# A change to a kernel

A Trainium2 kernel in Tile for eight cores. Each change is traced through the code before it is run; then its result is given, and at the end why.

## The inputs

From the reference program:

~~~python
kernel_name = 'mk_macaron_d1_jaxref_r8_df00b2'
~~~

The reference program's inputs, by name, type and shape, before any split over the cores:

~~~text
L0_attn_x: bfloat16 [4, 512, 128]
L0_attn_Wq: bfloat16 [128, 128]
L0_attn_Wk: bfloat16 [128, 128]
L0_attn_Wv: bfloat16 [128, 128]
L0_ffn_ln1_g: bfloat16 [128]
L0_ffn_ln1_b: bfloat16 [128]
L0_ffn_ln2_g: bfloat16 [128]
L0_ffn_ln2_b: bfloat16 [128]
L0_ffn_wq: bfloat16 [128, 128]
L0_ffn_bq: bfloat16 [128]
L0_ffn_wk: bfloat16 [128, 128]
L0_ffn_bk: bfloat16 [128]
L0_ffn_wv: bfloat16 [128, 128]
L0_ffn_bv: bfloat16 [128]
L0_ffn_wo: bfloat16 [128, 128]
L0_ffn_bo: bfloat16 [128]
L0_ffn_gate_w: bfloat16 [128, 8]
L0_ffn_gate_b: bfloat16 [8]
L0_ffn_w1: bfloat16 [8, 128, 512]
L0_ffn_b1: bfloat16 [8, 512]
L0_ffn_w2: bfloat16 [8, 512, 128]
L0_ffn_b2: bfloat16 [8, 128]
~~~

## The kernel

This version passes the check below.

~~~python
import math
import concourse.bass as bass
from concourse import mybir
from concourse.libnrt import (
    TRN2_NUM_CORES_PER_NODE as NODE,
    PhysicalAddress,
    get_dma_mask_from_physical,
    logical_to_physical_core_id,
)
from concourse.kernels.custom_comms.operand import DstId, remote_transfer
F32 = mybir.dt.float32
F16 = mybir.dt.float16
BF = mybir.dt.bfloat16
I32 = mybir.dt.int32
U32 = mybir.dt.uint32
A = mybir.ActivationFunctionType
O = mybir.AluOpType
X = mybir.AxisListType.X
EPS = 1e-5
SH = 0.25
NEG = -30000.0
C1 = 35.0
ISQ8 = 1.0 / math.sqrt(8.0)
ISQ128 = 1.0 / math.sqrt(128.0)
NE = 8
def input_shard_spec():
    return {"L0_attn_x": (("core_a", "core_b"), None, None)}
def _arms(tc, engines):
    for arm in tc.SwitchCoreId(engines, n=2 * NODE):
        yield arm, arm.logical % 8
def _send(cc, arm, rank, sem, src, dst, n_eng):
    base = arm.logical - arm.logical % 8
    pd = logical_to_physical_core_id(base + rank, arm.node_id_4, trn_type="TRN2")
    m = get_dma_mask_from_physical(arm.pa.phys, pd)
    es = [e for e in range(16) if m >> e & 1][:n_eng]
    assert len(es) == n_eng
    pa = PhysicalAddress.from_phys(pd)
    cc.remote_dma_fused(
        [
            remote_transfer(
                dst_ids=[DstId(rid=pa.rid, pnc=pa.pnc)],
                dma_engine_mask=sum(1 << e for e in es),
                remote_sem=sem.sem,
                src=src,
                dst=dst,
            )
        ]
    )
QC = [0, 2, 3]
QN = [128, 64, 64]
class Kern:
    def __init__(self, tc, ins, out, cp, wp, ps_s, ps_m, ps_v):
        self.tc, self.nc, self.ins, self.out = tc, tc.nc, ins, out
        self.cp, self.wp, self.ps_s, self.ps_m, self.ps_v = cp, wp, ps_s, ps_m, ps_v
    def mps(self, shape, dt=F32):
        return self.ps_m.tile(shape, dt, tag="m", name="m")
    def load(self):
        nc, tc, cp, ins = self.nc, self.tc, self.cp, self.ins
        p = lambda n: ins["L0_ffn_" + n]
        w = {n: cp.tile([128, 128], BF, name=n) for n in ("wk", "wq", "wv", "wo", "Wq", "Wk", "Wv")}
        self.w = w
        self.vb = cp.tile([128, 8], BF, name="vb")
        self.gw = cp.tile([128, 8], BF, name="gw")
        self.row = cp.tile([1, 8 * 128 + 128 + 8], BF, name="row")
        o = 0
        self.b1b = [cp.tile([128, 2048], BF, name=f"b1b{i}") for i in range(2)]
        self.b2r, o = self.row[:, o : o + 1024], o + 1024
        self.bor, o = self.row[:, o : o + 128], o + 128
        self.gbr = self.row[:, o : o + 8]
        self.w1 = [cp.tile([128, 4, 512], BF, name=f"w1{i}") for i in range(2)]
        self.w2 = cp.tile([128, 8, 4, 128], BF, name="w2")
        one = lambda ap: ap.rearrange("(o n) -> o n", o=1)
        col = lambda eng, i, n: eng.dma_start(out=self.vb[:, i : i + 1], in_=p(n)[:].rearrange("(p o) -> p o", o=1))
        self.xb = [cp.tile([128, 128], BF, name=f"xb{i}") for i in range(2)]
        self.xb23 = cp.tile([128, 2, 128], BF, name="xb23")
        xd = ins["L0_attn_x"]
        S, C, G = nc.sync, nc.scalar, nc.gpsimd
        col(C, 0, "ln1_g")
        col(C, 1, "ln1_b")
        col(C, 4, "bq")
        nc.scalar.preload_act_table_set("natural_log_exp_and_others")
        for arm, r in _arms(tc, [mybir.EngineType.SP]):
            h = r & 1
            S.dma_start(out=self.xb[0][:], in_=xd[0, h * 128 : h * 128 + 128, :])
            S.dma_start(out=self.xb[1][:], in_=xd[0, 128 - h * 128 : 256 - h * 128, :])
            for k in range(2):
                hh = h ^ k
                S.dma_start(
                    out=self.xb23[64 * k : 64 * k + 64, :, :],
                    in_=xd[0, 256:512, :].rearrange("(t s p) f -> s p t f", t=2, s=2)[hh],
                )
        for n in ("wq", "wk", "wv"):
            S.dma_start(out=w[n][:], in_=p(n)[:, :])
        col(S, 2, "ln2_g")
        col(S, 3, "ln2_b")
        for i in range(2):
            S.dma_start(out=self.w1[i][:], in_=p("w1")[4 * i : 4 * i + 4, :, :].rearrange("e h f -> h e f"))
            S.dma_start(out=self.b1b[i][:], in_=one(p("b1")[4 * i : 4 * i + 4, :].flatten()).to_broadcast([128, 2048]))
        S.dma_start(out=w["wo"][:], in_=p("wo")[:, :])
        col(S, 5, "bv")
        S.dma_start(out=self.bor, in_=one(p("bo")[:]))
        S.dma_start(out=self.gw[:], in_=p("gate_w")[:, :])
        S.dma_start(out=self.gbr, in_=one(p("gate_b")[:]))
        S.dma_start(out=self.w2[:], in_=p("w2")[:, :, :].rearrange("e (p c) h -> p e c h", c=4))
        S.dma_start(out=self.b2r, in_=one(p("b2")[:, :].flatten()))
        for n in ("Wq", "Wk", "Wv"):
            S.dma_start(out=w[n][:], in_=ins["L0_attn_" + n][:, :])
    def consts(self):
        nc, tc, cp = self.nc, self.tc, self.cp
        G, V = nc.gpsimd, nc.vector
        self.warm = cp.tile([128, 512], F16, name="warm")
        V.memset(self.warm[:], 0.0)
        self.eps = cp.tile([128, 2], F32, name="epst")
        V.memset(self.eps[:, 0:1], EPS)
        V.memset(self.eps[:, 1:2], EPS * EPS)
        self.mc1 = cp.tile([128, 1], F32, name="mc1")
        V.memset(self.mc1[:], -C1)
        self.mh2 = cp.tile([128, 4], F32, name="mh2")
        V.memset(self.mh2[:], -0.5)
        self.one1 = cp.tile([1, 128], F16, name="one1")
        V.memset(self.one1[:], 1.0)
        self.onesh = cp.tile([1, 128], F16, name="onesh")
        V.memset(self.onesh[:], 1.0 / (128.0 * SH))
        self.R = cp.tile([128, 72], F32, name="R")
        V.memset(self.R[:], 1.0)
        self.vaug = [[cp.tile([128, 8, 2, 9], F16, name=f"vaug{f}{c}") for c in range(4)] for f in range(2)]
        self.vaug2 = [cp.tile([128, 129], F16, name=f"vaug2{c}") for c in range(4)]
        for c in range(4):
            V.memset(self.vaug[0][c][:], 1.0)
        self.ident = cp.tile([128, 128], F16, name="ident")
        G.memset(self.ident[:], 1.0)
        G.affine_select(out=self.ident[:], in_=self.ident[:], compare_op=O.is_equal, fill=0.0, base=0, pattern=[[-1, 128]], channel_multiplier=1)
        mk = cp.tile([128, 4, 4], F32, name="mk")
        G.memset(mk[:], ISQ8)
        G.affine_select(out=mk[:], in_=mk[:], compare_op=O.is_ge, fill=0.0, base=0, pattern=[[-8, 4], [-32, 4]], channel_multiplier=1)
        G.affine_select(out=mk[:], in_=mk[:], compare_op=O.is_ge, fill=0.0, base=7, pattern=[[8, 4], [32, 4]], channel_multiplier=-1)
        self.mj = cp.tile([128, 4], F32, name="mj")
        self.vec = cp.tile([128, 6], F32, name="vec")
        self.g1, self.b1, self.g2, self.b2, self.bq, self.bv = (self.vec[:, i : i + 1] for i in range(6))
        V.tensor_reduce(self.mj[:], mk[:], axis=X, op=O.add)
    def consts1(self):
        G = self.nc.gpsimd
        G.tensor_copy(self.vec[:, 0:2], self.vb[:, 0:2])
        G.tensor_copy(self.vec[:, 4:5], self.vb[:, 4:5])
    def consts2(self):
        nc, tc, cp = self.nc, self.tc, self.cp
        G, V = nc.gpsimd, nc.vector
        G.tensor_copy(self.vec[:, 2:4], self.vb[:, 2:4])
        self.identb = cp.tile([128, 128], BF, name="identb")
        G.tensor_copy(self.identb[:], self.ident[:])
        self.ii = cp.tile([128, 64], F16, name="ii")
        G.tensor_tensor(self.ii[:], self.ident[:, 0:64], self.ident[:, 64:128], op=O.add)
        self.iot = cp.tile([128, 8], F32, name="iot")
        G.iota(self.iot[:], pattern=[[1, 8]], base=0, channel_multiplier=0, allow_small_or_imprecise_dtypes=True)
        self.iot2 = cp.tile([128, 4], F32, name="iot2")
        for i in range(2):
            G.tensor_copy(self.iot2[64 * i : 64 * i + 64, :], self.iot[64 * i : 64 * i + 64, i::2])
        self.mask1 = cp.tile([128, 128], F16, name="mask1")
        G.memset(self.mask1[:], 0.0)
        G.affine_select(out=self.mask1[:], in_=self.mask1[:], compare_op=O.is_ge, fill=NEG, base=0, pattern=[[1, 128]], channel_multiplier=-1)
        self.mask0 = cp.tile([128, 2, 2, 128], F16, name="mask0")
        for i in range(2):
            G.tensor_copy(self.mask0[:, i, i, :], self.mask1[:])
        for arm, r in _arms(tc, [mybir.EngineType.Pool]):
            h = r & 1
            G.memset(self.mask0[:, 0, 1, :], NEG if h else 0.0)
            G.memset(self.mask0[:, 1, 0, :], 0.0 if h else NEG)
            if h:
                G.memset(self.mask1[0:64, 64:128], NEG)
                G.memset(self.mask1[64:128, 0:64], 0.0)
        for c in range(4):
            G.memset(self.vaug2[c][:], 1.0)
            G.memset(self.vaug[1][c][:], 1.0)
    def warm_up(self, k):
        for _ in range(k):
            self.nc.tensor.matmul(self.V[:], lhsT=self.warm[:, 0:128], rhs=self.warm[:], start=True, stop=True, skip_group_check=True)
    def fill(self, src, k):
        for _ in range(k):
            self.nc.tensor.matmul(self.V[:, 432:512], lhsT=self.warm[:, 0:128], rhs=src, start=False, stop=False, skip_group_check=True)
    def prep_attn2(self):
        nc, cp = self.nc, self.cp
        t = self.mps([128, 2, 128], BF)
        nc.tensor.transpose(t[:, 0, :], self.w["Wq"][:], self.identb[:])
        nc.tensor.transpose(t[:, 1, :], self.w["Wk"][:], self.identb[:])
        wt = cp.tile([128, 2, 128], BF, name="wqkT")
        nc.vector.tensor_copy(wt[:], t[:])
        a = self.mps([128, 128])
        nc.tensor.matmul(a[:], lhsT=wt[:, 0, :], rhs=wt[:, 1, :], start=True, stop=True)
        self.A2 = cp.tile([128, 128], F16, name="A2")
        nc.vector.tensor_scalar(self.A2[:], a[:], ISQ128, None, op0=O.mult)
    def prep_out(self):
        nc, cp = self.nc, self.cp
        b = self.mps([1, 128])
        nc.tensor.matmul(b[:], lhsT=self.vb[:, 5:6], rhs=self.w["wo"][:], start=True, stop=False)
        nc.tensor.matmul(b[:], lhsT=self.one1[:, 0:1], rhs=self.bor, start=False, stop=True)
        self.bo2 = cp.tile([1, 128], F16, name="bo2")
        nc.vector.tensor_copy(self.bo2[:], b[:])
        t = self.mps([64, 2, 128])
        self.identp = cp.tile([128, 2, 8, 8], BF, name="identp")
        nc.gpsimd.tensor_copy(self.identp[:], self.identb[:].rearrange("p (a h d) -> p h a d", h=2, d=8))
        for hp in range(2):
            nc.tensor.matmul(t[:, hp, :], lhsT=self.identp[:, hp, :, :].rearrange("p a d -> p (a d)"), rhs=self.w["wo"][:], start=True, stop=True)
        self.wop = cp.tile([64, 2, 128], BF, name="wop")
        nc.vector.tensor_copy(self.wop[:], t[:])
    def prep_moe(self):
        nc, cp = self.nc, self.cp
        d = cp.tile([128, 1], F32, name="dcol")
        nc.gpsimd.tensor_scalar(d[:], self.b2, 1.0 / SH, None, op0=O.mult)
        nc.gpsimd.tensor_tensor(d[:], d[:], self.g2, op=O.subtract)
        nc.gpsimd.tensor_scalar(d[:], d[:], 1.0 / 128.0, None, op0=O.mult)
        D = cp.tile([128, 128], F16, name="Dm")
        nc.gpsimd.tensor_scalar(D[:], self.ident[:], self.g2, d[:], op0=O.mult, op1=O.add)
        self.W1 = [cp.tile([128, 512], F16, name=f"W1s{e}") for e in range(8)]
        self.GW = cp.tile([128, 8], F16, name="GWs")
        for e in range(8):
            c = self.mps([128, 512])
            nc.tensor.matmul(c[:], lhsT=D[:], rhs=self.w1[e // 4][:, e % 4, :], start=True, stop=True)
            nc.vector.scalar_tensor_tensor(self.W1[e][:], self.b1b[e // 4][:, e % 4 * 512 : e % 4 * 512 + 512], 1.0 / (128.0 * SH), c[:], op0=O.mult, op1=O.add)
            yield
        g = self.mps([128, 8])
        nc.tensor.matmul(g[:], lhsT=D[:], rhs=self.gw[:], start=True, stop=False)
        nc.tensor.matmul(g[:], lhsT=self.onesh[:], rhs=self.gbr, start=False, stop=True)
        nc.vector.tensor_copy(self.GW[:], g[:])
        self.prep_attn2()
        self.prep_out()
        yield
    def stats(self, mv, src, n=128):
        nc = self.nc
        st = self.wp.tile([128, 6], F32, tag="st", name="st", bufs=6)
        nc.vector.bn_stats(st[0:n], src)
        nc.vector.bn_aggr(mv, st[0:n])
    def rstd(self, out, var, n=128, k=1, double=False, act=True):
        nc = self.nc
        l = self.wp.tile([128, 4], F32, tag="ln", name="ln", bufs=8)[0:n, 0:k]
        if act:
            bias = self.eps[0:n, 1:2] if double else self.eps[0:n, 0:1]
            nc.scalar.activation(l, var, A.Ln, scale=1.0 + EPS if double else 1.0, bias=bias)
            nc.scalar.activation(out, l, A.Exp, scale=-0.5)
        else:
            if double:
                nc.vector.tensor_scalar(l, var, 1.0 + EPS, EPS * EPS, op0=O.mult, op1=O.add)
            else:
                nc.vector.tensor_scalar(l, var, EPS, None, op0=O.add)
            nc.gpsimd.tensor_tensor(out, l, self.mh2[0:n, 0:k], op=O.pow)
    def new_ffn(self, f, xs):
        cp = self.cp
        s = type("S", (), {})()
        s.f, s.xs = f, xs
        s.kT = [cp.tile([128, 128], F16, name=f"kT{f}{c}") for c in range(4)]
        s.Q = [cp.tile([128, 4, QN[t]], F16, name=f"Q{f}{t}") for t in range(3)]
        s.h0 = [cp.tile([QN[t], 128], F32, name=f"h0{f}{t}") for t in range(3)]
        s.started = [False] * 3
        s.st = {}
        return s
    def front_stats(self, s, cs, act):
        k = len(cs)
        mv = self.cp.tile([128, k, 2], F32, name=f"mvf{s.f}{cs[0]}")
        r = self.cp.tile([128, k], F32, name=f"rf{s.f}{cs[0]}")
        r0 = self.cp.tile([128, k], F32, name=f"r0f{s.f}{cs[0]}")
        for i, c in enumerate(cs):
            self.stats(mv[:, i, :], s.xs[c])
            s.st[c] = (mv[:, i, 0:1], r[:, i : i + 1], r0[:, i : i + 1])
        self.rstd(r[:], mv[:, :, 1], k=k, double=True, act=act)
        self.rstd(r0[:], mv[:, :, 1], k=k, act=act)
    def front(self, s, c, act):
        nc, wp = self.nc, self.wp
        x = s.xs[c]
        mu, r1, r0 = s.st[c]
        xn = wp.tile([128, 128], F16, tag="xnf", name="xnf")
        nc.vector.tensor_scalar(xn[:], x, mu, r1, op0=O.subtract, op1=O.mult)
        tp = self.mps([128, 128], F16)
        nc.tensor.transpose(tp[:], xn[:], self.ident[:])
        self.fill(xn[:, 0:80], self.ff)
        hnT = wp.tile([128, 128], F16, tag="hnT", name="hnT", bufs=3)
        if act:
            nc.scalar.activation(hnT[:], tp[:], A.Identity, scale=self.g1, bias=self.b1)
        else:
            nc.vector.tensor_scalar(hnT[:], tp[:], self.g1, self.b1, op0=O.mult, op1=O.add)
        qt = QC.index(c) if c in QC else None
        n = QN[qt] if qt is not None else 0
        kq = self.mps([128, 2, 128])
        if n:
            nc.tensor.matmul(kq[:, 0, 0:n], lhsT=self.w["wq"][:], rhs=hnT[:, 0:n], start=True, stop=True)
        nc.tensor.matmul(kq[:, 1, :], lhsT=self.w["wk"][:], rhs=hnT[:], start=True, stop=True)
        if n:
            nc.vector.scalar_tensor_tensor(
                s.Q[qt][:], kq[:, 0, 0:n].unsqueeze(1).to_broadcast([128, 4, n]), self.bq,
                self.mj[:].unsqueeze(2).to_broadcast([128, 4, n]), op0=O.add, op1=O.mult,
            )
        if act:
            nc.scalar.copy(s.kT[c][:], kq[:, 1, :])
        else:
            nc.vector.tensor_copy(s.kT[c][:], kq[:, 1, :])
        v = self.mps([128, 128])
        nc.tensor.matmul(v[:], lhsT=hnT[:], rhs=self.w["wv"][:], start=True, stop=True)
        self.fill(hnT[:, 0:80], self.ff)
        nc.vector.tensor_copy(self.vaug[s.f][c][:, :, :, 0:8], v[:].rearrange("p (a h d) -> p a h d", h=2, d=8))
        if n:
            nc.gpsimd.tensor_scalar(s.h0[qt][:], x[0:n], mu[0:n], r0[0:n], op0=O.subtract, op1=O.mult)
    def exp_step(self, s, qt, cs, gp):
        nc, wp = self.nc, self.wp
        n = QN[qt]
        pv = self.pv[qt]
        if not s.started[qt]:
            s.started[qt] = True
            nc.vector.memset(pv, 0.0)
        S = self.ps_s.tile([128, 2, len(cs), 4 * n], F32, tag="S", name="S")
        for i, c in enumerate(cs):
            for gg in range(2):
                rows = slice(32 * (2 * gp + gg), 32 * (2 * gp + gg) + 32)
                nc.tensor.matmul(S[:, gg, i, :], lhsT=s.kT[c][rows, :], rhs=s.Q[qt][rows, :, :].rearrange("p j q -> p (j q)"), start=True, stop=True)
        P = wp.tile([128, 2, len(cs), 4 * n], BF, tag="P", name="P", bufs=6)
        nc.scalar.activation(P[:].rearrange("p g c q -> p (g c q)"), S[:].rearrange("p g c q -> p (g c q)"), A.Exp, bias=self.mc1[:])
        for gg in range(2):
            for i, c in enumerate(cs):
                va = self.vaug[s.f][c][:].rearrange("p a h e -> p a (h e)")
                for a in range(2):
                    pr = 4 * gp + 2 * gg + a
                    if n == 128:
                        for hp in range(2):
                            j = 2 * a + hp
                            nc.tensor.matmul(pv[:, pr, 9 * hp : 9 * hp + 9], lhsT=P[:, gg, i, j * 128 : j * 128 + 128], rhs=va[:, pr, 8 * hp : 8 * hp + 9], start=False, stop=False, skip_group_check=True)
                    else:
                        nc.tensor.matmul(pv[:, pr, :], lhsT=P[:, gg, i, a * 128 : a * 128 + 128], rhs=va[:, pr, 0:17], start=False, stop=False, skip_group_check=True)
        self.fill(P[:, 0, 0, 0:80], self.keep)
    def steps(self, s, qt, cs):
        k = 128 // QN[qt]
        cs = list(cs)
        for i in range(0, len(cs), k):
            for gp in (0, 1):
                self.exp_step(s, qt, cs[i : i + k], gp)
                yield
    def tail(self, s, qt, dst, act, n_act):
        nc, wp = self.nc, self.wp
        n = QN[qt]
        pv = self.pv[qt]
        c0 = s.f * 32 + (0, 16, 24)[qt]
        pr = self.mps([128, 128])
        if n == 128:
            rec = self.R[:, c0 : c0 + 16].rearrange("p (a h) -> p a h", h=2)
            nc.vector.reciprocal(rec, pv[:, :, 8:10])
            on = wp.tile([128, 8, 2, 8], F16, tag="on", name="on")
            nc.vector.tensor_tensor(on[:], pv[:].rearrange("p a (h e) -> p a h e", h=2)[:, :, :, 0:8], rec.unsqueeze(3).to_broadcast([128, 8, 2, 8]), op=O.mult)
            tp = self.mps([128, 128], F16)
            nc.tensor.transpose(tp[:], on[:].rearrange("p a h d -> p (a h d)"), self.ident[:])
            oT = wp.tile([128, 128], F16, tag="oT", name="oT")
            nc.vector.tensor_copy(oT[:], tp[:])
            nc.tensor.matmul(pr[:], lhsT=self.one1[:], rhs=self.bo2[:], start=True, stop=False)
            nc.tensor.matmul(pr[:], lhsT=oT[:], rhs=self.w["wo"][:], start=False, stop=True)
        else:
            rec = self.R[:, c0 : c0 + 8]
            nc.vector.reciprocal(rec, pv[:, :, 8])
            on = wp.tile([128, 8, 8], F16, tag="on6", name="on6")
            for hp in range(2):
                h = slice(64 * hp, 64 * hp + 64)
                nc.vector.tensor_tensor(on[h], pv[h, :, 9 * hp : 9 * hp + 8], rec[h].unsqueeze(2).to_broadcast([64, 8, 8]), op=O.mult)
            tp = self.mps([64, 128], F16)
            nc.tensor.transpose(tp[:], on[:].rearrange("p a d -> p (a d)"), self.ident[:])
            oT = wp.tile([64, 128], F16, tag="oT6", name="oT6")
            nc.vector.tensor_copy(oT[:], tp[:])
            nc.tensor.matmul(pr[0:n], lhsT=self.one1[:, 0:n], rhs=self.bo2[:], start=True, stop=False)
            for hp in range(2):
                nc.tensor.matmul(pr[0:n], lhsT=oT[:, 64 * hp : 64 * hp + 64], rhs=self.wop[:, hp, :], start=False, stop=(hp == 1))
        xff = wp.tile([128, 128], F32, tag="xff", name="xff")
        nc.vector.tensor_tensor(xff[0:n], pr[0:n], s.h0[qt][:], op=O.add)
        yield
        mv = wp.tile([128, 2], F32, tag="mv2", name="mv2")
        self.stats(mv[0:n], xff[0:n], n)
        r2 = wp.tile([128, 1], F32, tag="r2", name="r2")
        self.rstd(r2[0:n], mv[0:n, 1:2], n=n, act=act)
        xn2 = wp.tile([128, 128], F16, tag="xn2", name="xn2")
        nc.vector.tensor_scalar(xn2[0:n], xff[0:n], mv[0:n, 0:1], r2[0:n], op0=O.subtract, op1=O.mult)
        tp2 = self.mps([128, 128], F16)
        nc.tensor.transpose(tp2[:, 0:n], xn2[0:n], self.ident[0:n, 0:n])
        xsT = wp.tile([128, 128], F16, tag="xsT", name="xsT")
        rp = 128 // n
        nc.vector.tensor_scalar(xsT[:].rearrange("p (r q) -> p r q", r=rp), tp2[:, 0:n].unsqueeze(1).to_broadcast([128, rp, n]), SH, None, op0=O.add)
        yield
        eb = rp
        mids = {}
        def mid(e0):
            m = self.mps([128, eb, 4, n])
            for i in range(eb):
                for c in range(4):
                    nc.tensor.matmul(m[:, i, c, :], lhsT=self.W1[e0 + i][:, c::4], rhs=xsT[:, 0:n], start=True, stop=True)
            mids[e0] = m
        lg = self.mps([128, 8])
        nc.tensor.matmul(lg[:], lhsT=xsT[:], rhs=self.GW[:], start=True, stop=True)
        mid(0)
        lgs = wp.tile([128, 8], F32, tag="lgs", name="lgs")
        nc.vector.tensor_copy(lgs[:], lg[:])
        mx = wp.tile([128, 8], F32, tag="mx", name="mx")
        nc.vector.max(mx[:], lgs[:])
        ix = wp.tile([128, 8], U32, tag="ix", name="ix")
        nc.vector.max_index(ix[:], mx[:], lgs[:])
        ixf = wp.tile([128, 1], F32, tag="ixf", name="ixf")
        nc.gpsimd.tensor_copy(ixf[:], ix[:, 0:1])
        mh = wp.tile([128, 8], F32, tag="mh", name="mh")
        iot = self.iot if rp == 1 else self.iot2
        nc.gpsimd.tensor_scalar(mh[:, 0 : 8 // rp], iot[:], ixf[:], 0.5, op0=O.is_equal, op1=O.mult)
        base = wp.tile([128, 128], F32, tag="base", name="base", bufs=4)
        nc.vector.scalar_tensor_tensor(base[0:n], xff[0:n], 0.5, s.xs[QC[qt]][0:n], op0=O.mult, op1=O.add)
        acc = base if rp == 1 else None
        yield
        for e0 in range(0, 8, eb):
            m = mids[e0]
            mr = wp.tile([128, eb, 4, n], F16, tag="mr%d" % n, name="mr", bufs=3)
            k = e0 // eb
            if (k + 1) * n_act // (8 // eb) > k * n_act // (8 // eb):
                nc.scalar.activation(mr[:], m[:], A.Relu)
            else:
                nc.vector.tensor_scalar(mr[:], m[:], 0.0, None, op0=O.max)
            if e0 + eb < 8:
                mid(e0 + eb)
            y = self.mps([128, 128])
            for c in range(-1, 4):
                for i in range(eb):
                    e = e0 + i
                    yo = y[i * n : i * n + n, :]
                    if c < 0:
                        nc.tensor.matmul(yo, lhsT=self.one1[:, 0:n], rhs=self.b2r[:, e * 128 : e * 128 + 128], start=True, stop=False)
                    else:
                        nc.tensor.matmul(yo, lhsT=mr[:, i, c, :], rhs=self.w2[:, e, c, :], start=False, stop=(c == 3))
            last = e0 + eb == 8
            if last and rp == 1:
                nxt = dst
            elif last:
                nxt = wp.tile([128, 128], F16, tag="acc6", name="acc6")[:]
            else:
                nxt = wp.tile([128, 128], F32, tag="acc", name="acc", bufs=4)[:]
            mk = mh[:, e0 // eb : e0 // eb + 1]
            if acc is None:
                nc.vector.tensor_scalar(nxt, y[:], mk, None, op0=O.mult)
            else:
                nc.vector.scalar_tensor_tensor(nxt, y[:], mk, acc[:] if e0 == 0 else acc, op0=O.mult, op1=O.add)
            acc = nxt
            yield
        if rp == 2:
            cm = self.mps([64, 128])
            nc.tensor.matmul(cm[:], lhsT=self.ii[:], rhs=acc, start=True, stop=True)
            nc.vector.tensor_tensor(dst, cm[:], base[0:n], op=O.add)
            yield
    def attn2(self, ph, act):
        nc, wp = self.nc, self.wp
        x1 = self.x1
        cs = ([0, 1], [2], [3])[ph]
        for c in cs:
            mv = wp.tile([128, 2], F32, tag="mvf", name="mvf", bufs=4)
            r = wp.tile([128, 1], F32, tag="r1f", name="r1f", bufs=4)
            self.stats(mv[:], x1[c][:])
            self.rstd(r[:], mv[:, 1:2], act=act)
            xn = wp.tile([128, 128], F16, tag="xnf", name="xnf")
            nc.vector.tensor_scalar(xn[:], x1[c][:], mv[:, 0:1], r[:], op0=O.subtract, op1=O.mult)
            tp = self.mps([128, 128], F16)
            nc.tensor.transpose(tp[:], xn[:], self.ident[:])
            nc.vector.tensor_copy(self.xT[c][:], tp[:])
            yield
        nq = 128 * len(cs)
        GT = wp.tile([128, 256], F16, tag="GT", name="GT")
        for i, c in enumerate(cs):
            g = self.mps([128, 128])
            nc.tensor.matmul(g[:], lhsT=self.A2[:], rhs=self.xT[c][:], start=True, stop=True)
            nc.vector.tensor_copy(GT[:, i * 128 : i * 128 + 128], g[:])
        ks = list(range(cs[-1] + 1))
        S = self.mps([128, len(ks), nq])
        if ph == 0:
            nc.tensor.matmul(S[:].rearrange("p a b -> p (a b)"), lhsT=self.ident[:], rhs=self.mask0[:].rearrange("p a b q -> p (a b q)"), start=True, stop=False, skip_group_check=True)
            for k in ks:
                nc.tensor.matmul(S[:, k, :], lhsT=self.xT[k][:], rhs=GT[:, 0:nq], start=False, stop=True, skip_group_check=True)
        else:
            for k in ks:
                last = k == cs[0]
                if last:
                    nc.tensor.matmul(S[:, k, :], lhsT=self.ident[:], rhs=self.mask1[:], start=True, stop=False)
                nc.tensor.matmul(S[:, k, :], lhsT=self.xT[k][:], rhs=GT[:, 0:nq], start=not last, stop=True)
        for c in cs:
            v = self.mps([128, 128])
            nc.tensor.matmul(v[:], lhsT=self.xT[c][:], rhs=self.w["Wv"][:], start=True, stop=True)
            nc.vector.tensor_copy(self.vaug2[c][:, 0:128], v[:])
        P = wp.tile([128, 4, 128], BF, tag="P2", name="P2")
        P = P[:].rearrange("p a b -> p (a b)")[:, 0 : len(ks) * nq].rearrange("p (k q) -> p k q", k=len(ks))
        nc.scalar.activation(P, S[:], A.Exp)
        yield
        for i, c in enumerate(cs):
            o = self.mps([128, 129])
            for k in ks:
                nc.tensor.matmul(o[:], lhsT=P[:, k, i * 128 : i * 128 + 128], rhs=self.vaug2[k][:], start=(k == 0), stop=(k == ks[-1]))
            rec = self.R[:, 64 + c : 65 + c]
            nc.vector.reciprocal(rec, o[:, 128:129])
            nc.vector.scalar_tensor_tensor(self.x2[c][:], o[:, 0:128], rec, x1[c][:], op0=O.mult, op1=O.add)
            yield
    def forward(self):
        nc, tc, cp = self.nc, self.tc, self.cp
        self.x1 = [cp.tile([128, 128], F32, name=f"x1{c}") for c in range(4)]
        self.x2 = [cp.tile([128, 128], F32, name=f"x2{c}") for c in range(4)]
        self.xT = [cp.tile([128, 128], F16, name=f"xT{c}") for c in range(4)]
        res = [cp.tile([QN[t], 128], BF, name=f"res{t}") for t in range(3)]
        allr = [cp.tile([QN[t], 8, 128], BF, name=f"allr{t}") for t in range(3)]
        x1 = self.x1
        xdst = [x1[1][:], x1[2][64:128, :], x1[3][64:128, :]]
        self.V = self.ps_v.tile([128, 512], F32, name="V")
        self.pv = [
            self.V[:, 0:160].rearrange("p (a e) -> p a e", e=20),
            self.V[:, 160:296].rearrange("p (a e) -> p a e", e=17),
            self.V[:, 296:432].rearrange("p (a e) -> p a e", e=17),
        ]
        self.keep, self.ff = 0, 8
        self.warm_up(12)
        with tc.collective(replica_groups=[list(range(8))], shared_outs=xdst + [a[:] for a in allr], sems=6) as cc:
            def send1(qt):
                for arm, r in _arms(tc, [mybir.EngineType.Pool]):
                    _send(cc, arm, r ^ 1, cc.sems[qt], x1[QC[qt]][0 : QN[qt], :], xdst[qt], 16)
            def send2(qt):
                for arm, r in _arms(tc, [mybir.EngineType.Pool]):
                    _send(cc, arm, 0, cc.sems[3 + qt], res[qt][:], allr[qt][:, r, :], NE)
            xs1 = [self.xb[0][:], self.xb[1][:], self.xb23[:, 0, :], self.xb23[:, 1, :]]
            s1 = self.new_ffn(0, xs1)
            s2 = self.new_ffn(1, [t[:] for t in self.x2])
            def run(g, k=10**9):
                for _ in range(k):
                    if next(g, "end") == "end":
                        return False
                return True
            def par(a, b, ka=1, kb=1):
                while True:
                    x = run(a, ka)
                    y = run(b, kb)
                    if not x and not y:
                        return
            def chain1(qt, act, n_act, fact):
                yield from self.tail(s1, qt, x1[QC[qt]][0 : QN[qt], :], act, n_act)
                send1(qt)
                yield
                cc.wait_inc(cc.sems[qt], 16, acquire=[xdst[qt]])
                yield from self.attn2(qt, act)
                self.front_stats(s2, ([0, 1], [2], [3])[qt], fact)
                for c in ([0, 1], [2], [3])[qt]:
                    self.front(s2, c, fact)
                    yield
            def chain2(qt, act, n_act):
                yield from self.tail(s2, qt, res[qt][:], act, n_act)
                send2(qt)
                yield
            def seq(*gs):
                for g in gs:
                    yield from g
            self.front_stats(s1, [0], True)
            self.front_stats(s1, [1, 2, 3], True)
            for c in range(4):
                self.front(s1, c, c == 0)
                if c == 0:
                    first = self.steps(s1, 0, [0, 1, 2, 3])
                    run(first, 1)
            self.consts2()
            self.keep = 1
            par(first, self.prep_moe(), 1, 1)
            self.keep = 6
            c0 = chain1(0, False, 0, False)
            par(self.steps(s1, 1, range(4)), c0, 1, 2)
            par(self.steps(s1, 2, range(4)), c0, 1, 2)
            c1 = chain1(1, False, 0, False)
            run(c1)
            c2 = chain1(2, False, 2, True)
            par(c2, seq(self.steps(s2, 0, [0, 1]), self.steps(s2, 1, [0, 1]), self.steps(s2, 0, [2])))
            run(self.steps(s2, 0, [3]))
            run(self.steps(s2, 1, [2, 3]))
            d0, d1 = chain2(0, False, 0), chain2(1, False, 0)
            par(self.steps(s2, 2, range(4)), d0, 1, 2)
            run(d0)
            run(d1)
            run(chain2(2, True, 2))
            for arm, r in _arms(tc, [mybir.EngineType.Pool, mybir.EngineType.SP]):
                if r == 0:
                    for qt in range(3):
                        n = QN[qt]
                        lo = (0, 256, 384)[qt]
                        cc.wait_inc(cc.sems[3 + qt], 8 * NE, acquire=[allr[qt][:]])
                        for h in range(2):
                            nc.sync.dma_start(
                                out=self.out[:, lo + h * n : lo + h * n + n, :].rearrange("b p f -> p b f"),
                                in_=allr[qt][:, h::2, :],
                            )
def kernel(tc, ins, outs):
    nc = tc.nc
    PS = bass.MemoryType.PSUM
    with (
        tc.tile_pool(name="cp", bufs=1) as cp,
        tc.tile_pool(name="wp", bufs=2) as wp,
        tc.tile_pool(name="ps_s", bufs=2, space=PS) as ps_s,
        tc.tile_pool(name="ps_m", bufs=3, space=PS) as ps_m,
        tc.tile_pool(name="ps_v", bufs=1, space=PS) as ps_v,
    ):
        k = Kern(tc, ins, outs[0], cp, wp, ps_s, ps_m, ps_v)
        k.consts()
        k.load()
        k.consts1()
        k.forward()
~~~

## The check

Each version is built for the chip and then run in the instruction-level simulator with its race detector on. The run must end, and the outputs must be finite and agree with the reference within bounds. A version can fail by a data race, a semaphore race, a deadlock, NaN or inf, wrong values, a read of memory that it has not written, or a refusal by the build. The simulator fills memory that was never written with NaN and refuses most reads of bytes that still belong to an earlier tile. Tile gives a tile its slot at its first write; tiles of one tag take their slots in the order in which the code first writes them, while other ready work may be reordered; a deadlock over slots is found when the kernel is built.

## Change 1, to the kernel above

~~~diff
--- before.py
+++ after.py
@@ -266,11 +266,11 @@
         nc, wp = self.nc, self.wp
         x = s.xs[c]
         mu, r1, r0 = s.st[c]
-        xn = wp.tile([128, 128], F16, tag="xnf", name="xnf")
+        xn = wp.tile([128, 128], F16, tag="xnf", name="xnf", bufs=4)
         nc.vector.tensor_scalar(xn[:], x, mu, r1, op0=O.subtract, op1=O.mult)
         tp = self.mps([128, 128], F16)
         nc.tensor.transpose(tp[:], xn[:], self.ident[:])
-        self.fill(xn[:, 0:80], self.ff)
+        self.fill(xn[:, 0:80], self.ff if c == 0 and s.f == 0 else 0)
         hnT = wp.tile([128, 128], F16, tag="hnT", name="hnT", bufs=3)
         if act:
             nc.scalar.activation(hnT[:], tp[:], A.Identity, scale=self.g1, bias=self.b1)
@@ -293,7 +293,7 @@
             nc.vector.tensor_copy(s.kT[c][:], kq[:, 1, :])
         v = self.mps([128, 128])
         nc.tensor.matmul(v[:], lhsT=hnT[:], rhs=self.w["wv"][:], start=True, stop=True)
-        self.fill(hnT[:, 0:80], self.ff)
+        self.fill(hnT[:, 0:80], self.ff if c == 0 and s.f == 0 else 0)
         nc.vector.tensor_copy(self.vaug[s.f][c][:, :, :, 0:8], v[:].rearrange("p (a h d) -> p a h d", h=2, d=8))
         if n:
             nc.gpsimd.tensor_scalar(s.h0[qt][:], x[0:n], mu[0:n], r0[0:n], op0=O.subtract, op1=O.mult)
@@ -449,7 +449,7 @@
             r = wp.tile([128, 1], F32, tag="r1f", name="r1f", bufs=4)
             self.stats(mv[:], x1[c][:])
             self.rstd(r[:], mv[:, 1:2], act=act)
-            xn = wp.tile([128, 128], F16, tag="xnf", name="xnf")
+            xn = wp.tile([128, 128], F16, tag="xnf", name="xnf", bufs=4)
             nc.vector.tensor_scalar(xn[:], x1[c][:], mv[:, 0:1], r[:], op0=O.subtract, op1=O.mult)
             tp = self.mps([128, 128], F16)
             nc.tensor.transpose(tp[:], xn[:], self.ident[:])
@@ -516,18 +516,9 @@
             xs1 = [self.xb[0][:], self.xb[1][:], self.xb23[:, 0, :], self.xb23[:, 1, :]]
             s1 = self.new_ffn(0, xs1)
             s2 = self.new_ffn(1, [t[:] for t in self.x2])
-            def run(g, k=10**9):
-                for _ in range(k):
-                    if next(g, "end") == "end":
-                        return False
-                return True
-            def par(a, b, ka=1, kb=1):
-                while True:
-                    x = run(a, ka)
-                    y = run(b, kb)
-                    if not x and not y:
-                        return
             def chain1(qt, act, n_act, fact):
+                while "prep" not in done:
+                    yield
                 yield from self.tail(s1, qt, x1[QC[qt]][0 : QN[qt], :], act, n_act)
                 send1(qt)
                 yield
@@ -541,34 +532,50 @@
                 yield from self.tail(s2, qt, res[qt][:], act, n_act)
                 send2(qt)
                 yield
-            def seq(*gs):
-                for g in gs:
-                    yield from g
+            def chain_prep():
+                self.front_stats(s1, [1, 2, 3], True)
+                for c in (1, 2, 3):
+                    self.front(s1, c, False)
+                    yield
+                self.consts2()
+                yield from self.prep_moe()
+            done, live = set(), []
+            def start(name, gen):
+                live.append((name, gen))
+            def tick():
+                for it in list(live):
+                    if next(it[1], "end") == "end":
+                        live.remove(it)
+                        done.add(it[0])
+            def exps(s, items, keep):
+                for qt, cs, need, after in items:
+                    while not all(n in done for n in need):
+                        tick()
+                    self.keep = keep
+                    for _ in self.steps(s, qt, cs):
+                        tick()
+                    for name, g in after:
+                        start(name, g())
             self.front_stats(s1, [0], True)
-            self.front_stats(s1, [1, 2, 3], True)
-            for c in range(4):
-                self.front(s1, c, c == 0)
-                if c == 0:
-                    first = self.steps(s1, 0, [0, 1, 2, 3])
-                    run(first, 1)
-            self.consts2()
-            self.keep = 1
-            par(first, self.prep_moe(), 1, 1)
-            self.keep = 6
-            c0 = chain1(0, False, 0, False)
-            par(self.steps(s1, 1, range(4)), c0, 1, 2)
-            par(self.steps(s1, 2, range(4)), c0, 1, 2)
-            c1 = chain1(1, False, 0, False)
-            run(c1)
-            c2 = chain1(2, False, 2, True)
-            par(c2, seq(self.steps(s2, 0, [0, 1]), self.steps(s2, 1, [0, 1]), self.steps(s2, 0, [2])))
-            run(self.steps(s2, 0, [3]))
-            run(self.steps(s2, 1, [2, 3]))
-            d0, d1 = chain2(0, False, 0), chain2(1, False, 0)
-            par(self.steps(s2, 2, range(4)), d0, 1, 2)
-            run(d0)
-            run(d1)
-            run(chain2(2, True, 2))
+            self.front(s1, 0, True)
+            start("prep", chain_prep())
+            C = [lambda q=q: chain1(q, *a) for q, a in enumerate(((False, 0, False), (False, 2, False), (False, 2, True)))]
+            D = [lambda q=q: chain2(q, *a) for q, a in enumerate(((False, 0), (False, 2), (True, 2)))]
+            exps(s1, [(0, [0], [], []), (0, [1, 2, 3], [], [("c0", C[0])]), (1, range(4), [], [("c1", C[1])]), (2, range(4), [], [("c2", C[2])])], 3)
+            exps(
+                s2,
+                [
+                    (0, [0, 1], ["c0"], []),
+                    (1, [0, 1], ["c1"], []),
+                    (0, [2], ["c1"], []),
+                    (0, [3], ["c2"], [("d0", D[0])]),
+                    (1, [2, 3], ["c2"], [("d1", D[1])]),
+                    (2, range(4), ["c2"], [("d2", D[2])]),
+                ],
+                3,
+            )
+            while live:
+                tick()
             for arm, r in _arms(tc, [mybir.EngineType.Pool, mybir.EngineType.SP]):
                 if r == 0:
                     for qt in range(3):
~~~

### Trace

**Step 1. The hunks.**
- Both `xnf` allocations go from the pool's two slots to `bufs=4`. Tag `xnf` in `wp` takes 2 more slots of 256 bytes per partition.
- The two `fill` calls in `front` run `self.ff` matmuls only for `c == 0 and s.f == 0`. They touch `V[:, 432:512]`.
- `run`, `par` and `seq` go. `chain1` gains a loop on `"prep" not in done`.
- `chain_prep`, `start`, `tick` and `exps` are new. They decide the order in which instructions are emitted.
- The schedule is replaced: `keep` is 3 throughout, `chain1(1)` gets `n_act` 2, and `chain2` gets 0, 2, 2. It alters the emission order of `pv`, `xT`, `vaug2`, `x1`, `x2`, the tag `m` tiles and `cc.sems`.

**Step 2. Fills and `xnf`.** Does any result depend on the dropped fills? They write columns 432 to 511 of `V`. `self.pv` ends at column 432, so nothing reads them. The bits of the columns that the `start=False` matmuls into `pv` write are set by `warm_up(12)`, which writes all 512 columns with `start=True`; the Trainium skill's PSUM page states that any matmul write sets the bits of its columns. Extra `xnf` slots only lengthen reuse.

**Step 3. Ticks of the first pass.** `front(s1, 0, True)` runs, then `start("prep", ...)`. Each yield of `steps` gives one `tick`.
- Item `(0, [0])`: n is 128, k is 1, two yields. Tick 1 emits `front(s1, 1)`, tick 2 `front(s1, 2)`.
- Item `(0, [1, 2, 3])`: six yields, ticks 3 to 8. Its first `exp_step` reads `kT[1]`, emitted in tick 1. Chunk 2 comes after tick 2, and chunk 3 after tick 3. Tick 4 runs `consts2` and expert 0; tick 8 reaches expert 4. Then `c0` is started.
- Item `(1, range(4))`: k is 2, four yields, ticks 9 to 12. Ticks 9 to 11 emit experts 5 to 7, while `c0` yields at `while "prep" not in done`. Tick 12 emits the gate, `prep_attn2` and `prep_out`. Then `c1` is started.
- Item `(2, range(4))`: ticks 13 to 16; `c2` is started after tick 16.

In tick 13, `list(live)` is prep, `c0`, `c1`. Prep ends and `done.add(it[0])` runs before `c0` is advanced, so `c0` and `c1` both enter `tail` in tick 13. The names `tail` needs (`W1`, `GW`, `bo2`, `wop`) are bound by tick 12. For `exp_step`, every `kT`, `Q` and `vaug[0]` precedes its reader.

**Step 4. Are `c0` and `c1` still in order at `attn2`?** In the removed schedule `c0` was exhausted by the second `par`, before `run(c1)`. Now they advance together.

Yields of `tail` for qt 0: n is 128, rp 1, eb 1. Three yields before the expert loop and eight inside it make 11, ticks 13 to 23. Tick 24 emits `send1(0)`. Tick 25 emits the wait and the first trip of `for c in cs` with c = 0, which writes `xT[0]`. Tick 26 writes `xT[1]`. Tick 27 emits S and writes `vaug2[0]` and `vaug2[1]`.

Yields for qt 1: n is 64, rp 2, eb 2. Three, then four, then one after `cm` make 8, ticks 13 to 20. Tick 21 emits `send1(1)`. Tick 22 emits `cc.wait_inc(cc.sems[1], ...)` and `attn2(1)` for c = 2, writing `xT[2]`. Tick 23 emits the rest: `ks = list(range(cs[-1] + 1))` is [0, 1, 2], and the loop emits
`nc.tensor.matmul(S[:, k, :], lhsT=self.xT[k][:], rhs=GT[:, 0:nq], ...)` with k = 0 first.

So the reader of `xT[0]` stands at tick 23 and its only writer at tick 25. Does anything else write `xT[0]`? The tiles are made in `forward` by `cp.tile`, and the sole write is `nc.vector.tensor_copy(self.xT[c][:], tp[:])` in `attn2`, with c in [0, 1] for phase 0 only. There is no memset. Dependencies follow emission order, so the later write cannot serve the earlier read; at best it is ordered behind it. `exps` checks `need` only before exponential steps, and `chain1(1)` waits only for `"prep"`. The read meets bytes that were never written, for k = 0 and for k = 1, on every core and every schedule.

**Step 5. Further along that path.** In tick 24, `c1` emits `o` matmuls with `rhs=self.vaug2[k][:]` for k = 0 and 1. Columns 0 to 127 there hold the 1.0 of `consts2`, since the values come in tick 27. That would give wrong values, but later. `c2` runs its tail in ticks 17 to 24, sends in 25, writes `xT[3]` in 26 and emits S in 27, by which time `xT[0]` and `xT[1]` exist and `c0` stands before it in `live`.

**Step 6. Slots, in case a build deadlock comes first.** Tag `m` has three slots; `c0`, `c1` and `c2` each carry one `mid` tile over a yield. When `y` of `c0` needs a slot in tick 20, c1's last `m` was already read in tick 19, so its slot is free or becomes free through a `mr` op that needs no `m` slot. `xsT` and `mh` have two slots. c1's last `mid(6)` is in tick 18, ahead of c2's `xsT` in the same tick; c1's last use of `mh` is in tick 19, ahead of c2's `mh`. With slots taken as they free up, nothing cycles in these places. How slots are chosen among several is not printed, so a small doubt remains.

**Step 7. Second pass.** The `memset` of `pv[0]` for s2 follows `"c0"`, and those of `pv[1]` and `pv[2]` follow `"c1"` and `"c2"`, so the tails of s1 have been emitted. The send order 1 before 0 is alike on all cores and each has its own semaphore, `cc.sems[qt]`.

**Step 8. Weighing.** The certain fault is the read of `xT[0]` and `xT[1]` by phase 1, two ticks and more before they are written. The wrong `vaug2` values are behind it. A slot deadlock is only a possibility, and a builder refusing a read of a tile without a writer is another. The forecast is a failure by a read of memory that was never written.

Verdict before the run: it reads memory that it has not written, or goes out of bounds (chance of passing: 3 in 100).

### Result

The version read memory that it had not written, or went out of bounds.

~~~text
concourse.bass_interp.WorkerFailure: Worker process crashed during simulation: 5 (exit code 1), 6 (exit code 1)
Worker 5 raised RuntimeError: Attempt to read data for sbuf tensor xT0_1226 (id: 55) accessed memory that's uninitialized
(The other workers' errors are in this exception's `raised`, and on stderr.)
~~~

## Trying a fix

Step 4 found it: `xT0_1226` is `xT[0]`, read uninitialized on workers 5 and 6 by `attn2(1)`. Every phase must be emitted after the previous one. A gate in `chain1`, behind `send1`, supplies that, also covers the `vaug2` reads of step 5, and leaves the tails interleaved.

~~~diff
--- before.py
+++ after.py
@@ -523,4 +523,6 @@
                 send1(qt)
                 yield
+                while qt and f"c{qt - 1}" not in done:
+                    yield
                 cc.wait_inc(cc.sems[qt], 16, acquire=[xdst[qt]])
                 yield from self.attn2(qt, act)
~~~

`c0` ends in tick 32, so `xT[2]` is emitted in tick 32 and `xT[3]` in tick 36, behind all writers of `xT` and `vaug2` that the phases read. `c0` waits for no later chain, so the ticks end. Emission before tick 22 and the relative order of `d0`, `d1` and `d2` stay as built. The gated wait carries no tag `m` tile. A slot deadlock or a fault the crash hid remains a small risk. Chance of passing: 90 in 100.

The patched version passed the check.

The run confirms that the gate ends the fault; the patched version was not run on a chip. The try has the read on "workers 5 and 6", but the message names it for worker 5 alone and gives only exit code 1 for worker 6. The gate adds more order than needed: phase 1 needs `attn2(0)`, yet is also emitted behind `front(s2, 0)` and `front(s2, 1)`, and phase 2 behind `front(s2, 2)`, which gives up that interleaving.

## Why change 1 failed

The rule comes from the code: phase 1 reads phase 0's keys, and Tile draws dependencies from emitted order, so `attn2(0)` must be emitted first. The passing kernel ensured this by draining `c0` in `par` before `run(c1)`. A chip would be harmed too (not run): the matmul would take leftover SBUF bytes as keys.

The trace in hindsight. Step 4 decided it, and the recount of its ticks agrees. One detail of step 4: it has `c0` exhausted by the second `par`; `par` returns only when both of its generators have ended, so that `par`, the first that takes `c0`, drains `c0`, before `run(c1)`. The second fault of step 5, phase 1 reading the 1.0 fill of `vaug2[0]` and `vaug2[1]`, is real in the code though no run shows it; the patched version lacks it, because `c0` enters `done` only after all of `attn2(0)`. The slot doubt of step 6 is settled for the failing build, since the program reached simulation, and the pass settles it for the patched version. The doubt of step 8, that the builder might refuse the read, is settled by the same simulation for this read of `xT[0]`, which does have a writer, emitted later.

To carry over. When generators that were drained one after another are advanced together, count each one's yields up to its writes and reads of every tile that it shares with another, and check that each read is emitted after the write whose value it needs and before the next write over those bytes.
